# Head-load gating on the sync queue of the attention block, and the engines' pass-marker semaphores

A Trainium2 kernel in raw Bass, reviewed for correctness before it was run.

## The reference

~~~python
import numpy as np
import jax
import jax.numpy as jnp
def _softmax(x, axis=-1):
    return jax.nn.softmax(x, axis=axis)
def _gelu(x):
    return jax.nn.gelu(x, approximate=True)
def _silu(x):
    return jax.nn.silu(x)
def _sigmoid(x):
    return jax.nn.sigmoid(x)
def _layernorm(x, axis=-1, eps=1e-05):
    m = jnp.mean(x, axis=axis, keepdims=True)
    v = jnp.var(x, axis=axis, keepdims=True)
    return (x - m) / jnp.sqrt(v + eps)
def _scatter_add(tgt, idx, src, axis=0):
    return tgt.at[idx].add(src)
def _segment_sum(src, seg, n):
    return jax.ops.segment_sum(src, seg, n)
kernel_name = 'mk_pixart_resid_d1_seqx_r4_71a25c'
def setup_inputs(seed: int=0):
    np.random.seed(seed)
    _w = jnp.asarray
    def _rec_inputs():
        import jax
        import jax.numpy as jnp
        _rk = jax.random.key(seed)
        x = -0.0002928 + 1 * jax.random.normal(jax.random.fold_in(_rk, 1), (4, 512, 512), jnp.float32)
        _lenS = 512 - jax.random.randint(jax.random.fold_in(_rk, 7), (4,), 0, max(1, 512 // 4) + 1, jnp.int32)
        _lenS2 = 512 - jax.random.randint(jax.random.fold_in(_rk, 8), (4,), 0, max(1, 512 // 4) + 1, jnp.int32)
        _ctx_2048P = jax.random.normal(jax.random.fold_in(_rk, 11), (4, 16, 512), jnp.float32)
        _ctx_2048c = jax.random.dirichlet(jax.random.fold_in(_rk, 511), 0.3 * jnp.ones((16,), jnp.float32), (4, 512))
        _ctx_2048t = jnp.einsum('bsk,bkd->bsd', _ctx_2048c, _ctx_2048P)
        _ctx_2048t = _ctx_2048t * jax.lax.rsqrt(jnp.mean(jnp.square(_ctx_2048t)) + 1e-12) * 0.953939
        ctx_2048 = -1.39393e-06 + 0.999914 * (_ctx_2048t + 0.3 * jax.random.normal(jax.random.fold_in(_rk, 611), (4, 512, 512), jnp.float32))
        itok_B_779_1933 = jax.random.randint(jax.random.fold_in(_rk, 12), (4,), 779, 1934, jnp.int32)
        return (x, ctx_2048, itok_B_779_1933)
    x, ctx_2048, itok_B_779_1933 = _rec_inputs()
    def _L0_xcond_setup():
        import jax, jax.numpy as jnp
        import numpy as np
        NUM_HEADS = 8
        HEAD_DIM = 64
        AVG_K_LENGTH = 20
        SCALE = 1.0 / (HEAD_DIM ** 0.5 * float(np.log(AVG_K_LENGTH)))
        key = jax.random.key(seed)
        k1, k2, k3, k4 = jax.random.split(key, 4)
        B, HD, LQ, LK = (4, NUM_HEADS * HEAD_DIM, 512, 512)
        q = jax.random.normal(k1, (B, HD, LQ), dtype=jnp.float32)
        k = jax.random.normal(k2, (B, HD, LK), dtype=jnp.float32)
        v = jax.random.normal(k3, (B, HD, LK), dtype=jnp.float32)
        k_length = jax.random.randint(k4, (B,), 128, LK + 1, dtype=jnp.int32)
        return {'q': q, 'k': k, 'v': v, 'k_length': k_length}
    _L0_xcond_all = _L0_xcond_setup()
    _L0_xcond_in = {k: v for k, v in _L0_xcond_all.items() if k in ()}
    del _L0_xcond_all
    def _L0_ffn_setup():
        import jax, jax.numpy as jnp
        import numpy as np
        B, S, D = (2, 512, 512)
        E, H, TOP_K = (8, 352, 2)
        SH = 352
        ROUTED_SCALE = 2.5
        key = jax.random.key(seed)
        ks = jax.random.split(key, 8)
        std = 0.02
        return {'x': jax.random.normal(ks[0], (B, S, D), jnp.float32), 'gate_w': jax.random.normal(ks[1], (E, D), jnp.float32) * std, 'w1': jax.random.normal(ks[2], (E, D, H), jnp.float32) * std, 'w3': jax.random.normal(ks[3], (E, D, H), jnp.float32) * std, 'w2': jax.random.normal(ks[4], (E, H, D), jnp.float32) * std, 'sw1': jax.random.normal(ks[5], (D, SH), jnp.float32) * std, 'sw3': jax.random.normal(ks[6], (D, SH), jnp.float32) * std, 'sw2': jax.random.normal(ks[7], (SH, D), jnp.float32) * std}
    _L0_ffn_all = _L0_ffn_setup()
    _L0_ffn_in = {k: v for k, v in _L0_ffn_all.items() if k in ('gate_w', 'w1', 'w2', 'w3', 'sw1', 'sw2', 'sw3')}
    del _L0_ffn_all
    return {'x': x, 'ctx_2048': ctx_2048, 'itok_B_779_1933': itok_B_779_1933, 'L0_ffn_gate_w': _L0_ffn_in['gate_w'], 'L0_ffn_w1': _L0_ffn_in['w1'], 'L0_ffn_w2': _L0_ffn_in['w2'], 'L0_ffn_w3': _L0_ffn_in['w3'], 'L0_ffn_sw1': _L0_ffn_in['sw1'], 'L0_ffn_sw2': _L0_ffn_in['sw2'], 'L0_ffn_sw3': _L0_ffn_in['sw3']}
def reference(x, ctx_2048, itok_B_779_1933, L0_ffn_gate_w, L0_ffn_w1, L0_ffn_w2, L0_ffn_w3, L0_ffn_sw1, L0_ffn_sw2, L0_ffn_sw3):
    import jax
    import jax.numpy as jnp
    def _L0_xcond_ref(q, k, v, k_length):
        import jax, jax.numpy as jnp
        import numpy as np
        NUM_HEADS = 8
        HEAD_DIM = 64
        AVG_K_LENGTH = 20
        SCALE = 1.0 / (HEAD_DIM ** 0.5 * float(np.log(AVG_K_LENGTH)))
        b, hd, lq = q.shape
        lk = k.shape[-1]
        d = hd // NUM_HEADS
        qh = q.reshape(b, NUM_HEADS, d, lq)
        kh = k.reshape(b, NUM_HEADS, d, lk)
        vh = v.reshape(b, NUM_HEADS, d, lk)
        s = SCALE * jnp.log(k_length.astype(jnp.float32))[:, None, None, None]
        attn = jnp.einsum('bhdq,bhdk->bhqk', qh, kh)
        attn = jax.nn.softmax(s * attn, axis=-1)
        out = jnp.einsum('bhqk,bhdk->bhdq', attn, vh)
        return out.reshape(b, hd, lq)
    def _L0_ffn_ref(x, gate_w, w1, w2, w3, sw1, sw2, sw3):
        import jax, jax.numpy as jnp
        import numpy as np
        B, S, D = (2, 512, 512)
        E, H, TOP_K = (8, 352, 2)
        SH = 352
        ROUTED_SCALE = 2.5
        b, s, d = x.shape
        xt = x.reshape(b * s, d)
        scores = jax.nn.sigmoid(xt @ gate_w.T)
        top_scores, top_idx = jax.lax.top_k(scores, TOP_K)
        top_scores = top_scores / (jnp.sum(top_scores, axis=-1, keepdims=True) + 1e-20)
        top_scores = top_scores * ROUTED_SCALE
        combine = jnp.sum(jax.nn.one_hot(top_idx, E, dtype=xt.dtype) * top_scores[..., None], axis=1)
        h = jnp.einsum('td,edh->eth', xt, w1)
        u = jnp.einsum('td,edh->eth', xt, w3)
        y = jnp.einsum('eth,ehd->etd', jax.nn.silu(h) * u, w2)
        routed = jnp.einsum('etd,te->td', y, combine)
        shared = jax.nn.silu(xt @ sw1) * (xt @ sw3) @ sw2
        return (routed + shared).reshape(b, s, d)
    x = x + _L0_xcond_ref(_layernorm(x, axis=-1), ctx_2048, ctx_2048, itok_B_779_1933)
    x = x + _L0_ffn_ref(_layernorm(x, axis=-1), L0_ffn_gate_w, L0_ffn_w1, L0_ffn_w2, L0_ffn_w3, L0_ffn_sw1, L0_ffn_sw2, L0_ffn_sw3)
    return x
_drawn_inputs = setup_inputs
def setup_inputs(seed=0):
    import zlib
    import numpy as np
    out = dict(_drawn_inputs(seed))
    spreads = {}
    factors = {}
    for name, (base, spread) in spreads.items():
        noise = np.random.default_rng([zlib.crc32(name.encode()), seed]).standard_normal(out[name].shape)
        drawn = base * np.exp(spread * noise) if base else spread * noise
        out[name] = jnp.asarray(drawn.astype(out[name].dtype))
    for name, factor in factors.items():
        out[name] = (out[name] * factor).astype(out[name].dtype)
    return out
~~~

## The kernel before

This version passed the check below.

Parts that the change does not touch are left out, as marked.

~~~python
from contextlib import ExitStack
import numpy as np
import concourse.bass as bass
from concourse import mybir
ALU = mybir.AluOpType
ACT = mybir.ActivationFunctionType
AX = mybir.AxisListType
F32 = mybir.dt.float32
F32R = mybir.dt.float32r
BF16 = mybir.dt.bfloat16
I32 = mybir.dt.int32
U32 = mybir.dt.uint32
P = 128
EPS = 1e-5
HEADS = 8
DH = 64
SCALE = 1.0 / (DH ** 0.5 * float(np.log(20)))
def attention_block(nc, ctx, dims, dram, keep):
    B, C, L = dims["B"], dims["C"], dims["L"]
    NH = B * HEADS
    NT = B * C // P
    KC = L // P
    def sb(name, shape, dt=F32):
        return ctx.enter_context(nc.sbuf_tensor(name, shape, dt))
    def sem(name):
        return ctx.enter_context(nc.semaphore(name))
    x1, xt = keep["x1"], keep["xt"]
    ident, ones_f = keep["ident"], keep["ones_f"]
    xd = [sb(f"xd{p}", [P, L]) for p in range(2)]
    kd = [sb(f"kd{p}", [P, L]) for p in range(2)]
    q_f = sb("q_f", [DH, L])
    q_hi = [sb(f"q_hi{p}", [P, L], F32R) for p in range(2)]
    q_lo = [sb(f"q_lo{p}", [P, L], F32R) for p in range(2)]
    k_hl = [sb(f"k_hl{p}", [P, L], F32R) for p in range(2)]
    k_h1 = [sb(f"k_h1{p}", [P, L], F32R) for p in range(2)]
    v_t = [sb(f"v_t{p}", [P, KC, P]) for p in range(2)]
    probs = [sb(f"probs{p}", [P, KC, L]) for p in range(2)]
    diag = sb("diag", [P, KC, P], F32R)
    recip = sb("recip", [P, L])
    recip_col = sb("recip_col", [P, L // 32])
    attn = [sb(f"attn{p}", [P, L]) for p in range(2)]
    x_hat = [sb(f"x_hat{p}", [P, L]) for p in range(2)]
    neg_ident = sb("neg_ident", [P, P])
    ones_r = sb("ones_r", [P, P], F32R)
    zeros_f = sb("zeros_f", [P, L])
    stats = [sb(f"stats{p}", [P, 6]) for p in range(2)]
    mv = [sb(f"mv{p}", [P, 2]) for p in range(2)]
    rstd = [sb(f"rstd{p}", [P, 2]) for p in range(2)]
    var_e = sb("var_e", [P, 1])
    minus_half = sb("minus_half", [P, 1])
    stats2 = sb("stats2", [P, 6])
    mv2 = sb("mv2", [P, 2])
    rstd2 = sb("rstd2", [P, 2])
    qmax = [sb(f"qmax{p}", [P, KC]) for p in range(2)]
    len_i = sb("len_i", [P, B], I32)
    len_f = sb("len_f", [P, B])
    len_ln = sb("len_ln", [P, B])
    s_pair = sb("s_pair", [P, NH // 2])
    ps_max = ctx.enter_context(nc.psum_tensor("ps_max", [P, 2, L], F32))
    ps_s = ctx.enter_context(nc.psum_tensor("ps_s", [P, KC, L], F32))
    ps_o = ctx.enter_context(nc.psum_tensor("ps_o", [P, L], F32))
    ps_t = ctx.enter_context(nc.psum_tensor("ps_t", [P, KC, P], F32))
    len_landed = sem("len_landed")
    x1_landed = sem("x1_landed")
    x_landed = [sem(f"x_landed{p}") for p in range(2)]
    k_landed = [sem(f"k_landed{p}") for p in range(2)]
    pad_stored = sem("pad_stored")
    ident_zero = sem("ident_zero")
    ident_made = sem("ident_made")
    consts_made = sem("consts_made")
    len_cast = sem("len_cast")
    len_logged = sem("len_logged")
    scale_made = sem("scale_made")
    stats_raw = sem("stats_raw")
    stats_made = sem("stats_made")
    rstd_step = sem("rstd_step")
    rstd_made = sem("rstd_made")
    qhi_made = sem("qhi_made")
    khi_made = sem("khi_made")
    kh1_made = sem("kh1_made")
    qf_made = sem("qf_made")
    lows_made = sem("lows_made")
    max_ready = sem("max_ready")
    max_taken = sem("max_taken")
    diag_made = sem("diag_made")
    row_ready = sem("row_ready")
    row_made = sem("row_made")
    vt_ready = sem("vt_ready")
    v_made = sem("v_made")
    s_ready = sem("s_ready")
    exp_done = sem("exp_done")
    pv_done = sem("pv_done")
    recip_made = sem("recip_made")
    attn_made = sem("attn_made")
    x1_made = sem("x1_made")
    stats2_raw = sem("stats2_raw")
    stats2_made = sem("stats2_made")
    rstd2_made = sem("rstd2_made")
    xhat_made = sem("xhat_made")
    xhat_stored = sem("xhat_stored")
    xt_ready = sem("xt_ready")
    xt_made = sem("xt_made")
    pool_passed, act_passed, dve_passed = sem("pool_passed"), sem("act_passed"), sem("dve_passed")
    x_rows = dram["x"].rearrange("b (h d) l -> (b h) d l", d=DH)
    c_rows = dram["ctx"].rearrange("b (h d) l -> (b h) d l", d=DH)
    xn_rows = dram["xn"]
    head_rows = [slice(0, DH), slice(DH, P)]
    block = ctx.enter_context(nc.Block("attention"))
    @block.sync
    def _(sp):
        def load(n, i, p):
            if not isinstance(n, int) or n >= 2:
                heads, halves = i * 2 + (p - 1), i * 4 + 2 * (p - 1)
                if not isinstance(n, int):
                    heads, halves = sp.snap(heads), sp.snap(halves)
                sp.wait_ge(len_landed, 16)
                sp.wait_ge(lows_made, halves)
                sp.wait_ge(kh1_made, heads)
                sp.wait_ge(vt_ready, heads)
            for half in head_rows:
                sp.dma_start(xd[p][half, :], x_rows[n]).then_inc(x_landed[p], 16)
            for half in head_rows:
                sp.dma_start(kd[p][half, :], c_rows[n]).then_inc(k_landed[p], 16)
        def store(t, p):
            sp.wait_ge(xhat_made, t + 1)
            sp.dma_start(xn_rows[bass.ts(t, P), :], x_hat[p][:, :]).then_inc(xhat_stored, 16)
        load(0, 0, 0)
        load(1, 0, 1)
        sp.dma_start(len_i[:, :], dram["lengths"].partition_broadcast(P)).then_inc(len_landed, 16)
        sp.dma_start(x1[:, :, :], dram["x"].rearrange("b (t p) l -> p (b t) l", p=P)).then_inc(x1_landed, 16)
        load(2, 1, 0)
        load(3, 1, 1)
        sp.wait_ge(consts_made, 1)
        sp.dma_start(xn_rows[NT * P:NT * P + P, :], zeros_f[:, :]).then_inc(pad_stored, 16)
        sp.dma_start(dram["out"][NT * P:NT * P + P, :], zeros_f[:, :]).then_inc(pad_stored, 16)
        load(4, 2, 0)
        load(5, 2, 1)
        with sp.Fori(0, (NT - 4) // 2) as k:
            for u in range(2):
                i = k * 2 + (3 + u)
                load(i * 2, i, 0)
                load(i * 2 + 1, i, 1)
                store(k * 2 + u, u)
        load(NH - 2, NT - 1, 0)
        load(NH - 1, NT - 1, 1)
        for t in range(NT - 4, NT):
            store(t, t % 2)
        sp.wait_ge(xhat_stored, 16 * NT)
        sp.wait_ge(pad_stored, 32)
    @block.gpsimd
    def _(pool):
        nc.gpsimd.memset(ident[:, :], 0.0).then_inc(ident_zero, 1)
        pool.wait_ge(ident_zero, 1)
        nc.gpsimd.affine_select(out=ident[:, :], in_=ident[:, :], compare_op=ALU.not_equal, fill=1.0, base=0,
                                pattern=[[-1, P]], channel_multiplier=1).then_inc(ident_made, 1)
        nc.gpsimd.memset(minus_half[:, :], -0.5).then_inc(ident_zero, 1)
        pool.wait_ge(ident_zero, 2)
        def inverse_sigma(made, count, mean_var, out):
            nc.gpsimd.tensor_scalar(var_e[:, :], mean_var[:, 1:2], EPS, None, ALU.add).then_inc(rstd_step, 1)
            pool.wait_ge(rstd_step, count * 2 + 1)
            nc.gpsimd.tensor_tensor(out[:, 0:1], var_e[:, :], minus_half[:, :], ALU.pow).then_inc(rstd_step, 1)
            pool.wait_ge(rstd_step, count * 2 + 2)
            pool.sem_inc(pool_passed, 1)
            nc.gpsimd.tensor_scalar(out[:, 1:2], mean_var[:, 0:1], out[:, 0:1], -1.0, ALU.mult,
                                    ALU.mult).then_inc(made, 1)
        def head_sigma(i, p, calls):
            pool.wait_ge(stats_made, 2 * i + p + 1)
            pool.sem_inc(pool_passed, 1)
            inverse_sigma(rstd_made, calls, mv[p], rstd[p])
        def add_attention(i, p):
            pool.wait_ge(attn_made, 2 * i + p + 1)
            rows = head_rows[p]
            nc.gpsimd.tensor_tensor(x1[rows, i, :], x1[rows, i, :], attn[p][rows, :], ALU.add).then_inc(x1_made, 1)
            pool.wait_ge(x1_made, 2 * i + p + 1)
        def tile_sigma(t, calls):
            pool.wait_ge(stats2_made, t + 1)
            pool.sem_inc(pool_passed, 1)
            inverse_sigma(rstd2_made, calls, mv2, rstd2)
        for n in range(4):
            head_sigma(n // 2, n % 2, n)
        pool.wait_ge(x1_landed, 16)
        add_attention(0, 0)
        head_sigma(2, 0, 4)
        with pool.Fori(1, NT - 2) as i:
            add_attention(i - 1, 1)
            head_sigma(i + 1, 1, i * 3 + 2)
            tile_sigma(i - 1, i * 3 + 3)
            add_attention(i, 0)
            head_sigma(i + 2, 0, i * 3 + 4)
        i = NT - 2
        add_attention(i - 1, 1)
        head_sigma(i + 1, 1, i * 3 + 2)
        tile_sigma(i - 1, i * 3 + 3)
        add_attention(i, 0)
        add_attention(i, 1)
        tile_sigma(i, i * 3 + 4)
        add_attention(i + 1, 0)
        add_attention(i + 1, 1)
        tile_sigma(i + 1, i * 3 + 5)
    @block.scalar
    def _(act):
        act.wait_ge(len_cast, 1)
        nc.scalar.activation(len_ln[:, :], len_f[:, :], ACT.Ln).then_inc(len_logged, 1)
        def highs(i, p):
            act.wait_ge(rstd_made, 2 * i + p + 1)
            act.wait_ge(x_landed[p], 32 * (i + 1))
            if not isinstance(i, int) or i >= 1:
                act.wait_ge(s_ready, 2 * (2 * i + p - 1))
            nc.scalar.activation(q_hi[p][:, :], xd[p][:, :], ACT.Identity, scale=rstd[p][:, 0:1],
                                 bias=rstd[p][:, 1:2]).then_inc(qhi_made, 1)
            act.wait_ge(k_landed[p], 32 * (i + 1))
            nc.scalar.activation(k_hl[p][:, :], kd[p][:, :], ACT.Copy).then_inc(khi_made, 1)
            nc.scalar.activation(k_h1[p][0:DH, :], kd[p][0:DH, :], ACT.Copy).then_inc(kh1_made, 1)
        def values(i, p):
            act.wait_ge(vt_ready, 2 * i + p + 1)
            if not isinstance(i, int) or i >= 1:
                act.wait_ge(pv_done, 2 * i + p - 1)
            nc.scalar.activation(v_t[p][:, :, head_rows[p]], ps_t[:, :, 0:DH], ACT.Copy).then_inc(v_made, 1)
        def max_row(i, p):
            act.wait_ge(row_ready, 2 * i + p + 1)
            nc.scalar.activation(q_lo[p][DH:DH + 1, :], ps_max[DH:DH + 1, 0, :], ACT.Copy).then_inc(row_made, 1)
        def exponents(i, p):
            if not isinstance(i, int) or i >= 1:
                act.wait_ge(pv_done, 2 * i + p - 1)
            for half in range(2):
                c = slice(half * KC // 2, (half + 1) * KC // 2)
                act.wait_ge(s_ready, 2 * (2 * i + p) + half + 1)
                act.sem_inc(act_passed, 1)
                nc.scalar.activation(probs[p][:, c, :], ps_s[:, c, :], ACT.Exp,
                                     scale=s_pair[:, bass.ts(i, 1)]).then_inc(exp_done, 1)
        def tile_high(t):
            act.wait_ge(xt_ready, t + 1)
            nc.scalar.activation(xt[:, :, bass.ts(t, P)], ps_t[:, :, :], ACT.Copy).then_inc(xt_made, 1)
        act.wait_ge(consts_made, 1)
        highs(0, 0)
        values(0, 0)
        max_row(0, 0)
        highs(0, 1)
        values(0, 1)
        max_row(0, 1)
        act.wait_ge(scale_made, 1)
        def step(i, p, tile=None):
            exponents(*((i, 1) if p == 0 else (i + 1, 0)))
            if tile is not None:
                tile_high(tile)
            highs(*((i + 1, 1) if p == 0 else (i + 2, 0)))
            max_row(i + 1, p)
            values(i + 1, p)
        exponents(0, 0)
        highs(1, 0)
# ... lines 251 to 266 left out
    def _(dve):
# ... lines 268 to 282 left out
        nc.vector.tensor_scalar(neg_ident[:, :], ident[:, :], -1.0, None, ALU.mult).then_inc(consts_made, 1)
        dve.wait_ge(len_landed, 16)
        nc.vector.tensor_copy(len_f[:, :], len_i[:, :]).then_inc(len_cast, 1)
        def head_stats(i, p):
# ... lines 287 to 290 left out
            dve.wait_ge(stats_raw, 2 * i + p + 1)
            dve.sem_inc(dve_passed, 1)
            nc.vector.bn_aggr(mv[p][:, :], stats[p][:, :]).then_inc(stats_made, 1)
        def lows(i, p):
# ... lines 295 to 330 left out
        def tile_stats(t):
            dve.wait_ge(x1_made, 2 * t + 2)
            nc.vector.bn_stats(stats2[:, :], x1[:, t, :]).then_inc(stats2_raw, 1)
            dve.wait_ge(stats2_raw, t + 1)
            dve.sem_inc(dve_passed, 1)
            nc.vector.bn_aggr(mv2[:, :], stats2[:, :]).then_inc(stats2_made, 1)
        def tile_norm(t, p):
# ... lines 338 to 435 left out
                    pe.wait_ge(exp_done, 2 * (2 * i + p) + c // 2 + 1)
                last = nc.tensor.matmul(ps_o[:, :], v_t[p][:, c, :], probs[p][:, c, :], start=c == 0,
                                        stop=c == KC - 1)
            if KC - 1 in chunks:
                last.then_inc(pv_done, 1)
        def turn_tile(t, p, copied):
            pe.wait_ge(xhat_made, t + 1)
            pe.wait_ge(v_made, copied)
            for c in range(KC):
                last = nc.tensor.transpose(ps_t[:, c, :], x_hat[p][:, bass.ts(c, P)], ident[:, :])
            last.then_inc(xt_ready, 1)
        pe.wait_ge(ident_made, 1)
        pe.wait_ge(consts_made, 7)
        for n in range(2):
            max_scores(0, n, 0)
            turn_values(0, n)
            max_scores(0, n, 1)
            spread_row(0, n)
        scores(0, 0)
        def step(i, p, tile=None, buffer=0):
            scores(*((i, 1) if p == 0 else (i + 1, 0)))
            max_scores(i + 1, p, 0)
            if tile is not None:
                turn_tile(tile, buffer, 2 * i + 2)
            weigh_values(i, p, [0])
            max_scores(i + 1, p, 1)
            turn_values(i + 1, p, tile)
            weigh_values(i, p, [1, 2])
            spread_row(i + 1, p)
            weigh_values(i, p, [3])
        step(0, 0)
        step(0, 1)
        step(1, 0)
        step(1, 1)
        with pe.Fori(0, (NT - 4) // 2) as k:
            for u in range(2):
                i = k * 2 + (2 + u)
                step(i, 0, k * 2 + u, u)
                step(i, 1)
        i = NT - 2
        step(i, 0, i - 2, i % 2)
        scores(i + 1, 0)
        max_scores(i + 1, 1, 0)
        weigh_values(i, 1, [0])
        max_scores(i + 1, 1, 1)
        turn_values(i + 1, 1)
        weigh_values(i, 1, [1, 2])
        spread_row(i + 1, 1)
        weigh_values(i, 1, [3])
        scores(i + 1, 1)
        turn_tile(i - 1, (i - 1) % 2, NH)
        weigh_values(i + 1, 0, range(KC))
        weigh_values(i + 1, 1, range(KC))
        for t in range(NT - 2, NT):
            pe.wait_ge(xt_made, t)
            turn_tile(t, t % 2, NH)
def experts_block(nc, ctx, dims, dram, keep):
    T, L, E, H = dims["T"], dims["L"], dims["E"], dims["H"]
    NT = T // P
    GROUP = 2 * P
    NS = T // GROUP
    NX = 2 * T // GROUP + E - 1
    KC = L // P
    MH = -(-H // P)
    HR = [min(P, H - m * P) for m in range(MH)]
    assert NS == 8 and NX % 2 == 1 and KC == 4 and MH == 3 and E == 8
    def sb(name, shape, dt=F32):
        return ctx.enter_context(nc.sbuf_tensor(name, shape, dt))
    def ps(name, shape, dt=F32):
        return ctx.enter_context(nc.psum_tensor(name, shape, dt))
    def sem(name):
        return ctx.enter_context(nc.semaphore(name))
    x1, xt, ident, ones_f = keep["x1"], keep["xt"], keep["ident"], keep["ones_f"]
    w1_f, w3_f, w2_f = sb("w1_f", [P, KC, H]), sb("w3_f", [P, KC, H]), sb("w2_f", [P, MH, L])
    w1_hi, w3_hi, w2_hi = ([sb(f"w{n}_hi{p}", [P, c, f], F32R) for p in range(2)]
                           for n, c, f in ((1, KC, H), (3, KC, H), (2, MH, L)))
    w1_lo, w3_lo, w2_lo = ([sb(f"w{n}_lo{p}", [P, c, f], F32R) for p in range(2)]
                           for n, c, f in ((1, KC, H), (3, KC, H), (2, MH, L)))
    x_hi = sb("x_hi", [P, KC, GROUP], F32R)
    x_lo = sb("x_lo", [P, KC, GROUP], F32R)
    x_rows = [[sb(f"x_rows{p}{j}", [P, L]) for j in range(2)] for p in range(2)]
    silu = sb("silu", [P, MH, GROUP])
    g_f = sb("g_f", [P, MH, GROUP])
    g_hi = sb("g_hi", [P, MH, GROUP], F32R)
    g_lo = sb("g_lo", [P, MH, GROUP], F32R)
    y_sb = [sb(f"y_sb{j}", [P, L]) for j in range(2)]
    slots = [sb(f"slots{p}", [P, 2, 2], U32) for p in range(2)]
    gate_sb = sb("gate_sb", [E, L])
    gate_t = sb("gate_t", [P, KC, E])
    logits_t = sb("logits_t", [E, T])
    e_neg = sb("e_neg", [P, NT, E])
    e_one = sb("e_one", [P, NT, E])
    score = sb("score", [P, NT, E])
    top = sb("top", [P, NT, 8])
    top_i = sb("top_i", [P, NT, 8], U32)
    top_f = sb("top_f", [P, NT, 2])
    iota_e = sb("iota_e", [P, E])
    chosen = [sb(f"chosen{j}", [P, NT, E]) for j in range(2)]
    either = sb("either", [P, NT, E], BF16)
    top_sum = sb("top_sum", [P, NT])
    top_inv = sb("top_inv", [P, NT])
    upper = sb("upper", [P, P], BF16)
    ones_b = sb("ones_b", [P, P], BF16)
    running = sb("running", [P, E, NT])
    before = sb("before", [P, E])
    count = sb("count", [P, E])
    need = sb("need", [P, E])
    need_up = sb("need_up", [P, E])
    ends = sb("ends", [P, E])
    starts = sb("starts", [P, E])
    place_a = sb("place_a", [P, E, NT])
    place_b = sb("place_b", [P, E, NT])
    place_c = sb("place_c", [P, E, NT])
    picked = [sb(f"picked{j}", [P, NT, E]) for j in range(2)]
    dest_f = sb("dest_f", [P, 2, NT])
    dest = sb("dest", [P, 2, NT], U32)
    entry = sb("entry", [P, NT, 2, 2], U32)
    iota_g = sb("iota_g", [1, NX + 1])
    past = sb("past", [1, NX + 1, E])
    group_f = sb("group_f", [1, NX + 1])
    group_e = sb("group_e", [1, NX + 1], I32)
    table = sb("table", [P, 2 * NX, 2], U32)
    ps_h = [ps(f"ps_h{m}", [P, 2, GROUP]) for m in range(MH)]
    ps_y = [ps(f"ps_y{j}", [P, L]) for j in range(2)]
    ps_x = [ps(f"ps_x{j}", [P, KC, P]) for j in range(2)]
    ps_r = ps("ps_r", [P, 4, P])
    names = """gate_landed gate_turned gate_made logits_ready logits_made logits_turned exp_made score_step
        top_made entry_iota iota_made either_made ranks_ready route_step dest_made group_made consts_set upper_zero
        upper_made table_preset table_filled table_landed xhi_made xlo_made hu_ready silu_made gf_made ghi_made
        glo_made y_ready y_taken out_stored whi_made wlo_made slots_made turned add_done w2_landed w1_landed
        w3_landed entry_made pool_passed2""".split()
    S = {n: sem(n) for n in names}
    x_landed = [sem(f"rows_landed{p}") for p in range(2)]
    out, xn, slot_table = dram["out"], dram["xn"], dram["slots"]
    block = ctx.enter_context(nc.Block("experts"))
    def peeled(v):
        return isinstance(v, int)
    @block.sync
    def _(sp):
        def load_weights(k, w1, w3, w2):
            if not peeled(k) or k:
                sp.wait_ge(S["wlo_made"], 4 * k - 3)
            sp.dma_start(w1_f[:, :, :], w1.rearrange("(c p) h -> p c h", p=P)).then_inc(S["w1_landed"], 16)
            if not peeled(k) or k:
                sp.wait_ge(S["wlo_made"], 4 * k - 2)
            sp.dma_start(w3_f[:, :, :], w3.rearrange("(c p) h -> p c h", p=P)).then_inc(S["w3_landed"], 16)
            if not peeled(k) or k:
                sp.wait_ge(S["wlo_made"], 4 * k)
            full = (MH - 1) * P
            sp.dma_start(w2_f[:, 0:MH - 1, :],
                         w2[0:full].rearrange("(m p) n -> p m n", p=P)).then_inc(S["w2_landed"], 16)
            sp.dma_start(w2_f[0:HR[-1], MH - 1, :], w2[full:H]).then_inc(S["w2_landed"], 16)
        def load_group(s):
            e = sp.value_load(group_e[0:1, bass.ds(s, 1)], min_val=0, max_val=E - 1)
            load_weights(s + 1, dram["w1"][e], dram["w3"][e], dram["w2"][e])
        def store(t):
            sp.wait_ge(S["y_taken"], t + 1)
            sp.dma_start(out[bass.ts(t, P), :], x1[:, t, :]).then_inc(S["out_stored"], 16)
        sp.dma_start(gate_sb[:, :], dram["gate"]).then_inc(S["gate_landed"], 16)
        load_weights(0, dram["sw1"], dram["sw3"], dram["sw2"])
        with sp.Fori(0, 2 * NS - 4) as t:
            store(t)
        sp.wait_ge(S["group_made"], 1)
        load_group(0)
        for t in range(2 * NS - 4, 2 * NS):
            store(t)
        with sp.Fori(1, NX) as s:
            load_group(s)
    @block.gpsimd
    def _(pool):
        nc.gpsimd.memset(upper[:, :], 1.0).then_inc(S["upper_zero"], 1)
        pool.wait_ge(S["upper_zero"], 1)
        nc.gpsimd.affine_select(out=upper[:, :], in_=upper[:, :], compare_op=ALU.is_gt, fill=0.0, base=0,
                                pattern=[[1, P]], channel_multiplier=-1).then_inc(S["upper_made"], 1)
        nc.gpsimd.iota(iota_e[:, :], [[1, E]], base=0, channel_multiplier=0,
                       allow_small_or_imprecise_dtypes=True).then_inc(S["iota_made"], 1)
        nc.gpsimd.iota(iota_g[:, :], [[1, NX + 1]], base=0, channel_multiplier=0,
                       allow_small_or_imprecise_dtypes=True).then_inc(S["iota_made"], 1)
        nc.gpsimd.iota(entry[:, :, :, 0], [[P, NT], [0, 2]], base=0, channel_multiplier=1).then_inc(S["entry_iota"], 1)
        nc.gpsimd.iota(table[:, :, 0], [[0, 2 * NX]], base=T, channel_multiplier=1).then_inc(S["entry_iota"], 1)
        nc.gpsimd.iota(table[:, :, 1], [[0, 2 * NX]], base=0, channel_multiplier=0).then_inc(S["entry_iota"], 1)
        pool.wait_ge(S["entry_iota"], 3)
        table_dram = slot_table.rearrange("(g p) w -> p g w", p=P)
        pool.dma_start(table_dram, table[:, :, :]).then_inc(S["table_preset"], 16)
        pool.wait_ge(S["table_preset"], 16)
        pool.wait_ge(S["dest_made"], 1)
        pool.wait_ge(S["entry_made"], 1)
        for i in range(NT):
            for j in range(2):
                nc.gpsimd.indirect_dma_start(
                    slot_table, bass.IndirectOffsetOnAxis(ap=dest[:, j, i:i + 1], axis=0), entry[:, i, j, :],
                    None).then_inc(S["table_filled"], 16)
        pool.wait_ge(S["table_filled"], 16 * 2 * NT)
        pool.dma_start(table[:, :, :], table_dram).then_inc(S["table_landed"], 16)
        pool.wait_ge(S["table_landed"], 16)
        def fetch(s, k, p):
            if not peeled(s) or s >= 2:
                pool.wait_ge(S["add_done"], 32 * (s - 1))
                pool.wait_ge(S["turned"], 2 * (s - 1))
            nc.gpsimd.tensor_copy(slots[p][:, :, :], table[:, bass.ts(s, 2), :]).then_inc(S["slots_made"], 1)
            pool.wait_ge(S["slots_made"], s + 1)
            pool.sem_inc(S["pool_passed2"], 1)
            for j in range(2):
                nc.gpsimd.indirect_dma_start(
                    x_rows[p][j][:, :], None, xn,
                    bass.IndirectOffsetOnAxis(ap=slots[p][:, j, 0:1], axis=0)).then_inc(x_landed[p], 16)
        def add(s, p):
            for j in range(2):
                pool.wait_ge(S["y_taken"], 2 * (NS + s) + j + 1)
                if j or not peeled(s) or s:
                    pool.wait_ge(S["add_done"], 16 * (2 * s + j))
                pool.sem_inc(S["pool_passed2"], 1)
                nc.gpsimd.indirect_dma_start(
                    out, bass.IndirectOffsetOnAxis(ap=slots[p][:, j, 0:1], axis=0), y_sb[j][:, :], None,
                    compute_op=ALU.add).then_inc(S["add_done"], 16)
        fetch(0, 0, 0)
        fetch(1, 0, 1)
        pool.wait_ge(S["out_stored"], 16 * 2 * NS)
        for s in range(2):
            add(s, s)
            fetch(s + 2, 1, s)
        with pool.Fori(1, (NX - 3) // 2) as k:
            for p in range(2):
                add(k * 2 + p, p)
                fetch(k * 2 + (2 + p), k + 1, p)
        for s in range(NX - 3, NX):
            add(s, s % 2)
            if s + 2 < NX:
                fetch(s + 2, (s + 2) // 2, s % 2)
        pool.wait_ge(S["add_done"], 32 * NX)
    @block.scalar
    def _(act):
        def split_x(G, j, s=None):
            if not peeled(G) or G:
                act.wait_ge(S["hu_ready"], 3 * G)
            if s is None:
                source = xt[:, :, bass.ds(G * GROUP + j * P, P)]
            else:
                act.wait_ge(S["turned"], 2 * s + j + 1)
                source = ps_x[j][:, :, :]
            nc.scalar.activation(x_hi[:, :, bass.ts(j, P)], source, ACT.Copy).then_inc(S["xhi_made"], 1)
        def gate(G, m):
            act.wait_ge(S["hu_ready"], 3 * G + m + 1)
            nc.scalar.activation(silu[0:HR[m], m, :], ps_h[m][0:HR[m], 0, :], ACT.Silu).then_inc(S["silu_made"], 1)
        def weight_y(G, s, p):
            for j in range(2):
                act.wait_ge(S["y_ready"], 2 * G + j + 1)
                act.wait_ge(S["slots_made"], s + 1)
                if not peeled(s) or s:
                    act.wait_ge(S["add_done"], 16 * (2 * s - 1 + j))
                nc.scalar.activation(y_sb[j][:, :], ps_y[j][:, :], ACT.Copy,
                                     scale=slots[p][:, j, 1:2].bitcast(F32)).then_inc(S["y_taken"], 1)
        def split_w(k, p, part, free):
            if free is not None:
                act.wait_ge(S["y_ready"], free)
            if part == 0:
                act.wait_ge(S["w1_landed"], 16 * (k + 1))
                nc.scalar.activation(w1_hi[p][:, :, :], w1_f[:, :, :], ACT.Copy).then_inc(S["whi_made"], 1)
            elif part == 1:
                act.wait_ge(S["w3_landed"], 16 * (k + 1))
                nc.scalar.activation(w3_hi[p][:, :, :], w3_f[:, :, :], ACT.Copy).then_inc(S["whi_made"], 1)
            else:
                act.wait_ge(S["w2_landed"], 32 * (k + 1))
                nc.scalar.activation(w2_hi[p][:, 0:MH - 1, :], w2_f[:, 0:MH - 1, :],
                                     ACT.Copy).then_inc(S["whi_made"], 1)
                nc.scalar.activation(w2_hi[p][0:HR[-1], MH - 1, :], w2_f[0:HR[-1], MH - 1, :],
                                     ACT.Copy).then_inc(S["whi_made"], 1)
        act.wait_ge(S["gate_turned"], 1)
        nc.scalar.activation(gate_t[:, :, :], ps_r[:, 0, 0:KC * E].rearrange("p (c e) -> p c e", e=E),
                             ACT.Copy).then_inc(S["gate_made"], 1)
        for q in range(T // L):
            act.wait_ge(S["logits_ready"], q + 1)
            nc.scalar.activation(logits_t[:, bass.ts(q, L)], ps_y[q % 2][0:E, :], ACT.Copy).then_inc(S["logits_made"], 1)
        act.wait_ge(S["logits_turned"], 1)
        nc.scalar.activation(e_neg[:, :, :], ps_r[:, 0, :].rearrange("p (i e) -> p i e", e=E), ACT.Exp,
                             scale=-1.0).then_inc(S["exp_made"], 1)
        for part in range(3):
            split_w(0, 0, part, None)
        split_x(0, 0)
        split_x(0, 1)
        def shared_step(G):
            for m in range(MH):
                gate(G, m)
            split_x(G + 1, 0)
            split_x(G + 1, 1)
        with act.Fori(0, NS - 1) as G:
            shared_step(G)
        for m in range(MH):
            gate(NS - 1, m)
            split_w(1, 1, m, None)
        split_x(NS, 0, 0)
        split_x(NS, 1, 0)
        def expert_step(s, p):
            G = s + NS
            for m in range(MH):
                split_w(s + 2, p, m, 2 * G)
                gate(G, m)
            split_x(G + 1, 0, s + 1)
            split_x(G + 1, 1, s + 1)
            weight_y(G, s, p)
        for s in range(2):
            expert_step(s, s)
        with act.Fori(1, (NX - 1) // 2) as k:
            for p in range(2):
                expert_step(k * 2 + p, p)
        for m in range(MH):
            gate(NS + NX - 1, m)
        weight_y(NS + NX - 1, NX - 1, (NX - 1) % 2)
    @block.vector
    def _(dve):
        def split_x(G, j, s=None):
            dve.wait_ge(S["xhi_made"], 2 * G + j + 1)
            source = xt[:, :, bass.ds(G * GROUP + j * P, P)] if s is None else ps_x[j][:, :, :]
            nc.vector.tensor_tensor(x_lo[:, :, bass.ts(j, P)], source, x_hi[:, :, bass.ts(j, P)].bitcast(F32),
                                    ALU.subtract).then_inc(S["xlo_made"], 1)
        def hidden(G, m):
            r = HR[m]
            dve.wait_ge(S["silu_made"], 3 * G + m + 1)
            nc.vector.tensor_tensor(g_f[0:r, m, :], silu[0:r, m, :], ps_h[m][0:r, 1, :],
                                    ALU.mult).then_inc(S["gf_made"], 1)
            dve.wait_ge(S["gf_made"], 3 * G + m + 1)
            if not peeled(G) or G:
                dve.wait_ge(S["y_ready"], 2 * G)
            nc.vector.tensor_copy(g_hi[0:r, m, :], g_f[0:r, m, :]).then_inc(S["ghi_made"], 1)
            dve.wait_ge(S["ghi_made"], 3 * G + m + 1)
            nc.vector.tensor_tensor(g_lo[0:r, m, :], g_f[0:r, m, :], g_hi[0:r, m, :].bitcast(F32),
                                    ALU.subtract).then_inc(S["glo_made"], 1)
        def add_x1(G):
            for j in range(2):
                dve.wait_ge(S["y_ready"], 2 * G + j + 1)
                t = G * 2 + j
                nc.vector.tensor_tensor(x1[:, t, :], ps_y[j][:, :], x1[:, t, :], ALU.add).then_inc(S["y_taken"], 1)
        def split_w(k, p, part):
            dve.wait_ge(S["whi_made"], 4 * k + part + 1)
            if part < 2:
                f, hi, lo = ((w1_f, w1_hi[p], w1_lo[p]), (w3_f, w3_hi[p], w3_lo[p]))[part]
                nc.vector.tensor_tensor(lo[:, :, :], f[:, :, :], hi[:, :, :].bitcast(F32),
                                        ALU.subtract).then_inc(S["wlo_made"], 1)
                return
            nc.vector.tensor_tensor(w2_lo[p][:, 0:MH - 1, :], w2_f[:, 0:MH - 1, :],
                                    w2_hi[p][:, 0:MH - 1, :].bitcast(F32), ALU.subtract).then_inc(S["wlo_made"], 1)
            dve.wait_ge(S["whi_made"], 4 * k + 4)
# ... lines 778 to 817 left out
        dve.wait_ge(S["entry_iota"], 3)
        dve.sem_inc(S["entry_made"], 1)
        ranks = ps_r[:, 1, :].rearrange("p (e i) -> p e i", e=E)
        totals = ps_r[:, 2, :]
# ... lines 822 to 868 left out
        def expert_step(s, p):
            G = s + NS
# ... lines 871 to 954 left out
def build(nc, ins, out):
    x = ins["x"]
    B, C, L = x.shape
    E, _, H = ins["L0_ffn_w1"].shape
    T = B * C
    NT = T // P
    NX = 2 * T // (2 * P) + E - 1
    dims = {"B": B, "C": C, "L": L, "T": T, "E": E, "H": H, "routed_scale": 2.5}
    dram = {
# ... lines 964 to 966 left out
        "xn": nc.dram_tensor("xn", (T + P, L), F32, kind="Internal").ap(),
        "slots": nc.dram_tensor("slots", (NX * 2 * P, 2), U32, kind="Internal").ap(),
    }
    with ExitStack() as common:
        def sb(name, shape):
            return common.enter_context(nc.sbuf_tensor(name, shape, F32))
# ... lines 973 to 977 left out
_INS = ['x', 'ctx_2048', 'itok_B_779_1933', 'L0_ffn_gate_w', 'L0_ffn_w1', 'L0_ffn_w2', 'L0_ffn_w3', 'L0_ffn_sw1',
        'L0_ffn_sw2', 'L0_ffn_sw3']
def kernel(**inputs):
# ... lines 981 to 984 left out
    for name in _INS:
        a = np.ascontiguousarray(inputs[name])
        arrays[f"in_{name}_dram"] = a
        aps[name] = nc.dram_tensor(f"in_{name}_dram", a.shape, mybir.dt.from_np(a.dtype), kind="ExternalInput").ap()
    shape = inputs["x"].shape
    rows = shape[0] * shape[1]
    out = nc.dram_tensor("out_0_dram", (rows + P, shape[2]), F32, kind="ExternalOutput").ap()
# ... lines 992 to 995 left out
~~~

## The change

The change tidies how the sync engine gates its double-buffered head loads. The load helper drops its wait on the lengths transfer and keeps the three waits that say the previous contents of `xd[p]` and `kd[p]` have been consumed. It then bumps a new `sp_passed` marker, as the Pool, Activation and Vector streams already do after some of their waits. The Pool marker in the experts block is renamed `gather_passed`, after the indirect transfers it precedes.

~~~diff
--- before.py
+++ after.py
@@ -99,9 +99,9 @@
     xhat_made = sem("xhat_made")
     xhat_stored = sem("xhat_stored")
     xt_ready = sem("xt_ready")
     xt_made = sem("xt_made")
-    pool_passed, act_passed, dve_passed = sem("pool_passed"), sem("act_passed"), sem("dve_passed")
+    pool_passed, act_passed, dve_passed, sp_passed = (sem(f"{e}_passed") for e in ("pool", "act", "dve", "sp"))
     x_rows = dram["x"].rearrange("b (h d) l -> (b h) d l", d=DH)
     c_rows = dram["ctx"].rearrange("b (h d) l -> (b h) d l", d=DH)
     xn_rows = dram["xn"]
     head_rows = [slice(0, DH), slice(DH, P)]
@@ -112,12 +112,12 @@
             if not isinstance(n, int) or n >= 2:
                 heads, halves = i * 2 + (p - 1), i * 4 + 2 * (p - 1)
                 if not isinstance(n, int):
                     heads, halves = sp.snap(heads), sp.snap(halves)
-                sp.wait_ge(len_landed, 16)
                 sp.wait_ge(lows_made, halves)
                 sp.wait_ge(kh1_made, heads)
                 sp.wait_ge(vt_ready, heads)
+                sp.sem_inc(sp_passed, 1)
             for half in head_rows:
                 sp.dma_start(xd[p][half, :], x_rows[n]).then_inc(x_landed[p], 16)
             for half in head_rows:
                 sp.dma_start(kd[p][half, :], c_rows[n]).then_inc(k_landed[p], 16)
@@ -562,9 +562,9 @@
     names = """gate_landed gate_turned gate_made logits_ready logits_made logits_turned exp_made score_step
         top_made entry_iota iota_made either_made ranks_ready route_step dest_made group_made consts_set upper_zero
         upper_made table_preset table_filled table_landed xhi_made xlo_made hu_ready silu_made gf_made ghi_made
         glo_made y_ready y_taken out_stored whi_made wlo_made slots_made turned add_done w2_landed w1_landed
-        w3_landed entry_made pool_passed2""".split()
+        w3_landed entry_made gather_passed""".split()
     S = {n: sem(n) for n in names}
     x_landed = [sem(f"rows_landed{p}") for p in range(2)]
     out, xn, slot_table = dram["out"], dram["xn"], dram["slots"]
     block = ctx.enter_context(nc.Block("experts"))
@@ -633,9 +633,9 @@
                 pool.wait_ge(S["add_done"], 32 * (s - 1))
                 pool.wait_ge(S["turned"], 2 * (s - 1))
             nc.gpsimd.tensor_copy(slots[p][:, :, :], table[:, bass.ts(s, 2), :]).then_inc(S["slots_made"], 1)
             pool.wait_ge(S["slots_made"], s + 1)
-            pool.sem_inc(S["pool_passed2"], 1)
+            pool.sem_inc(S["gather_passed"], 1)
             for j in range(2):
                 nc.gpsimd.indirect_dma_start(
                     x_rows[p][j][:, :], None, xn,
                     bass.IndirectOffsetOnAxis(ap=slots[p][:, j, 0:1], axis=0)).then_inc(x_landed[p], 16)
@@ -643,9 +643,9 @@
             for j in range(2):
                 pool.wait_ge(S["y_taken"], 2 * (NS + s) + j + 1)
                 if j or not peeled(s) or s:
                     pool.wait_ge(S["add_done"], 16 * (2 * s + j))
-                pool.sem_inc(S["pool_passed2"], 1)
+                pool.sem_inc(S["gather_passed"], 1)
                 nc.gpsimd.indirect_dma_start(
                     out, bass.IndirectOffsetOnAxis(ap=slots[p][:, j, 0:1], axis=0), y_sb[j][:, :], None,
                     compute_op=ALU.add).then_inc(S["add_done"], 16)
         fetch(0, 0, 0)
~~~

## The check

The check is the build for the chip, then a run in the instruction-level simulator with its race detector on. The run must end, and the outputs must be finite and agree with the reference within bounds. The ways it can end:

A. it passes
B. a data race: two accesses to the same memory (SBUF, PSUM or DRAM) that nothing orders, a PSUM bank conflict among them
C. a semaphore race: a wait that different increments can meet, or an increment or clear that is not ordered with a wait and can change what the wait sees
D. deadlock or hang: instructions wait on each other for ever, whether the build finds the cycle, the simulator stops, or the run times out
E. NaN or inf turns up in an output or on the way
F. wrong values: finite, but they differ from the reference by more than the check allows
G. a read of memory that was never written or still holds another tile's data, or an access out of bounds
H. the build refuses the kernel: no space, an operand or instruction that the hardware rules do not allow, or a check of the builder such as low-precision accumulation
I. the chip stops the program with an error

## The review, before the run

**What the removed wait ordered.** `len_landed` is raised once, by the lengths DMA. Its data consumer waits for itself on the Vector engine: `dve.wait_ge(len_landed, 16)` stands directly before `tensor_copy(len_f, len_i)`. The sync engine never reads `len_i`, and the loads write only `xd[p]` and `kd[p]`. So the removed line protected no bytes that the loads touch.

**Reuse of `xd[p]` and `kd[p]`.** Head n = 2i+p replaces head n-2. The three gates require:
- `lows_made >= 4i+2(p-1)`, which is two increments for each of the n-1 heads through n-2.
- `kh1_made >= 2i+p-1`, which is n-1 heads.
- `vt_ready >= 2i+p-1`, also n-1 heads.

For n=2 these are 2, 1, 1. For n=3 they are 4, 2, 2. For n=31 (i=15, p=1) they are 60, 30, 30. Each is exactly the count through head n-2.

On ACT, `k_h1` follows `q_hi` and `k_hl` in stream order, so `kh1_made` covers its reads. `vt_ready` covers the PE transposes of values. `lows_made` covers the Vector reads. The body of `lows` is not shown, but it is unchanged and the old version leaned on the same counts. All three waits still precede both pairs of DMAs.

**Semaphore races on `x_landed[p]` and `k_landed[p]`.** Two DMAs add 16 each per head, and ACT waits for the full `32 * (i + 1)`. The DMA skill page warns that overlapping transfers on one semaphore can satisfy a wait with mixed partial increments. That could happen only if a buffer's next load were issued before its previous load was observed. `kh1_made` follows ACT's waits on both semaphores, so the next load to the same buffer comes after those waits. `len_landed` played no part in that chain. The buffers for p=0 and p=1 have separate semaphores.

**The new increment.** `sp_passed` has no waiter, so it can neither release anything early nor leave anything waiting. Heads 2–5 are peeled, the loop covers i=3..14 (heads 6–29), and heads 30–31 follow. That is 30 increments. The same idiom already runs on Pool, ACT and DVE, inside hardware loops on Pool. The four-name generator unpacks to four semaphores. One more semaphore leaves the total under the 256 on the core, of which some are reserved.

**Deadlock.** The change removes one condition and adds an instruction that does not block. The lengths DMA is still issued after `load(1, 0, 1)` and before any gated load, so `len_cast` and `scale_made` still proceed. Stores keep their position and their `xhat_made` counts.

**End of block.** `xhat_stored >= 16 * NT` and `pad_stored >= 32` still close the sync stream. DVE's own wait shows that the lengths DMA has finished.

**The rename.** `gather_passed` replaces `pool_passed2` in `names` and in both uses, `fetch` and `add`. The experts Pool stream is shown in full and has no other use. It counts 23 + 46 = 69 increments, with no waiter. It does not collide with another visible name.

**Shapes, dtypes, numerics, uninitialised reads.** No operand, address, dtype or arithmetic changes. The snapped `heads` and `halves` registers feed the same waits.

**Least trusted place.** It is the gate in `load`, where one wait was removed and a marker was put between the last wait and the DMA. If the old wait served some ordering other than the length data, that would show as a race on `xd`/`kd` or on their landing semaphores. The counts above close both without it. A smaller risk is the builder or detector objecting to a sync-engine increment that nobody waits on, though unwaited markers are already accepted on three other engines.

Chances: A 83%, B 5%, C 5%, D 2%, E 0.5%, F 1%, G 0.5%, H 2.5%, I 0.5%.

Forecast: A

## The result

The version passed the check.

## Why

**The removed wait was already implied.** The gate in `load` keeps `sp.wait_ge(kh1_made, heads)`, and `heads` is at least 1 for every gated load: i=1, p=0 gives 1.

`kh1_made` rises on ACT inside `highs`. ACT's stream opens with `act.wait_ge(len_cast, 1)`, and `len_cast` rises on the Vector engine's `tensor_copy(len_f, len_i)`, right after `dve.wait_ge(len_landed, 16)`. So a sync engine past `kh1_made` already has the lengths DMA behind it. Dropping `sp.wait_ge(len_landed, 16)` removes no ordering.

**The buffers are protected by the three kept waits.** Head n = 2i+p overwrites what head n-2 used. The waits ask for `halves` = 4i+2(p-1) and `heads` = 2i+p-1:
- n=2: 2 and 1.
- n=3: 4 and 2.
- n=31: 60 and 30.

Each `heads` value covers heads 0 to n-2. In ACT order, `k_h1` comes after `q_hi` and `k_hl`, so `kh1_made` closes ACT's reads of `xd[p]` and `kd[p]`. `highs` itself waits on `rstd_made`, which follows `stats_made`. By the code, a formula one head lower in all three waits would let `load(2, 1, 0)` write `xd[0]` while head 0 was still being read, which would be a data race. Not run.

**The landing semaphores cannot mix trips.** Each head adds 32 to `x_landed[p]` and 32 to `k_landed[p]`, and ACT waits for `32 * (i + 1)`. The next load into the same buffer is issued only after `kh1_made`, which comes after both of those waits.

**Order on the sync queue.** The lengths DMA stands after `load(1, 0, 1)` and before `load(2, 1, 0)`. Had it been moved behind `load(2, 1, 0)`, the sync engine would stop at that load's gate, at its `kh1_made` wait at the latest, with the lengths DMA later in its own stream. ACT would stop at its opening `len_cast` wait, which precedes its first `highs`. Neither could move. This slip would deadlock with or without the removed line. Not run.

**The markers.** `sp_passed` is raised 30 times, for heads 2 to 31. `gather_passed` is raised 23 times in `fetch` and 46 times in `add`. No printed line waits on either, so neither can release or block anything. The rename changes `names` and both printed uses. A forgotten use would have failed on the lookup in `S` at build time, and the pass shows there is none.

**What stays open.** The version before had the lengths wait and no sync marker, and it passed. This version has the marker and no lengths wait, and it passed. A version with neither was not run, so nothing shows whether the checker needs the marker; the dependency chain above does not. The body of `lows`, part of `head_stats` and most of the tensor-engine helpers are left out, so their reads of `xd` and `kd` are inferred from the unchanged counts and the two passes.

## On a chip

The pass shows the ordering holds in the simulator; behaviour and timing on a chip were not run. The DMA skill page says that only the full completion count means all data has landed. By the code, each printed wait on `x_landed[p]` or `k_landed[p]` in the attention block asks for the full 32 per head, and no printed line waits on the markers.

## The review in hindsight

The forecast was right. The deciding step was to separate what the removed line waited for from what the loads write: "So the removed line protected no bytes that the loads touch." The counts for n=2, 3 and 31 then closed reuse of the buffers.

The argument had one real gap. The review left open that "the old wait served some ordering other than the length data" and relied on the counts to answer that. A shorter and stronger closing was in the printed code. ACT's first line is `act.wait_ge(len_cast, 1)`, so any satisfied `kh1_made` wait for 1 or more implies `len_landed` has reached 16. The removed wait was redundant as ordering for everything behind the gate, not only for `xd` and `kd`.

The deadlock paragraph noted that the lengths DMA comes before any gated load. It did not say that this position is essential, because the first gated load depends through ACT on that DMA.

## What to carry to other kernels

When a wait is removed, look for a kept wait, in the same stream and ahead of the same instructions, that already implies it through other engines' streams, and check each link of that chain. If there is none, name the bytes it guarded. Recount the kept waits at the first, second and last trip against the last reader of the reused buffer. For an added marker increment, search for a waiter: with none, no wait depends on it.
